# A change to a kernel

A Trainium2 kernel in raw Bass. Each change is traced through the code before it is run; then its result is given, and at the end why.

## The inputs

The reference program's inputs, by name, type and shape:

~~~text
x: float32 [2, 256, 512]
ctx_4096: float32 [2, 512, 512]
L0_attn_Wq: float32 [512, 4096]
L0_attn_bq: float32 [4096]
L0_attn_Wk: float32 [512, 4096]
L0_attn_bk: float32 [4096]
L0_attn_Wv: float32 [512, 4096]
L0_attn_bv: float32 [4096]
L0_attn_Wo: float32 [4096, 512]
L0_attn_bo: float32 [512]
L0_attn_gq: float32 [4096]
L0_attn_gk: float32 [4096]
L0_xattn_x1_scale: float32 [1]
L0_xattn_x1_zp: float32 [1]
L0_xattn_x2_scale: float32 [1]
L0_xattn_x2_zp: float32 [1]
L0_ffn_base_W: float32 [512, 512]
L0_ffn_base_b: float32 [512]
L0_ffn_router_W: float32 [15, 512]
L0_ffn_router_b: float32 [15]
L0_ffn_A: float32 [8, 16, 512]
L0_ffn_B: float32 [8, 512, 16]
L0_ffn_expert_map: int32 [15]
~~~

## The kernel

This version passes the check below. Parts that the changes do not touch are left out, as marked.

~~~python
from contextlib import ExitStack
import concourse.bass as bass
from concourse import mybir
F32 = mybir.dt.float32
F32R = mybir.dt.float32r
BF16 = mybir.dt.bfloat16
I32 = mybir.dt.int32
ALU = mybir.AluOpType
ACT = mybir.ActivationFunctionType
AX = mybir.AxisListType
P = 128
B, S, D = 2, 256, 512
T = B * S
NT = T // P
NC = D // P
SKV = 512
NH, DH = 32, 128
NP = NH // 2
NS = 2 * NH
PW = 2 * DH
INNER = NH * DH
NE, RK, NR = 8, 16, 15
RA = P + NR + 1
EPS_LN, EPS_RMS = 1e-5, 1e-6
ROUND = 12582912.0
MID = 128.0
QMIN, QMAX = 0.0, 255.0
U1 = 2 * NH
def decoder_layer(nc, x, ctx_t, wk, wq, wv, wo, bk, bq, bv, bo, gk, gq, qscal, ra_w, base_b, router_b, bm_w,
                  expert_map, out):
    st = ExitStack()
    with st:
# ... lines 33 to 46 left out
        def here(name, shape, dt, at=None):
            return place(name, shape, dt, at)[0]
        xnt_hi = here("xnt_hi", [P, NC, T], F32R)
        xnt_lo = here("xnt_lo", [P, NC, T], F32R)
        k_all, k_at = place("k_all", [P, NH, T], F32)
        q_all, q_at = place("q_all", [P, NH, T], F32)
        v_hi, vh_at = place("v_hi", [P, 2, NT, PW], F32R)
        v_lo, vl_at = place("v_lo", [P, 2, NT, PW], F32R)
        k_hi, kh_at = place("k_hi", [P, T], F32R)
        k_lo, kl_at = place("k_lo", [P, T], F32R)
# ... lines 57 to 60 left out
        o_hi = here("o_hi", [P, T], F32R)
        o_lo = here("o_lo", [P, T], F32R)
        wo_hi = here("wo_hi", [P, D], F32R)
        wo_lo = here("wo_lo", [P, D], F32R)
        raw, raw_at = place("raw", [P, 4, 512], F32)
# ... lines 66 to 73 left out
        bv_c = here("bv_c", [P, NH], F32)
# ... lines 75 to 91 left out
        acc_k = here("acc_k", [P, T], F32, vh_at + half)
        acc_q = here("acc_q", [P, T], F32, vh_at + half + 2048)
        rkb = here("rkb", [P, T], F32, vl_at + half)
        diag = here("diag", [P, NT, P], F32, vl_at + half + 2048)
        square = here("square", [P, 2, T], F32, pt_at)
        xin = here("xin", [P, NT, D], F32, q_at + (NH - NT) * T * 4)
# ... lines 98 to 111 stand in the diff
        corr = here("corr", [P, B, SKV], F32, q_at + 8 * KS)
        hw = here("hw", [P, NT, P], F32, q_at + 10 * KS)
        ones_b = here("ones_b", [P, P], BF16, q_at + 11 * KS)
        small_at = q_at + 12 * KS
        emf = here("emf", [P, NR], F32, small_at)
        onehot = here("onehot", [P, NE, NR], F32, small_at + 128)
        logit = here("logit", [P, NT, NR], F32, small_at + 1024)
        pr = here("pr", [P, NT, NR], F32, small_at + 1536)
        top8 = here("top8", [P, NT, 8], F32, small_at + 2048)
        cut = here("cut", [P, NT, NR], F32, small_at + 2304)
        kept = here("kept", [P, NT, NR], F32, small_at + 2560)
        spread = here("spread", [P, NT, NE, NR], F32, small_at + 3072)
        gate = here("gate", [P, NT, NE], F32, small_at + 5120)
        fsm = here("fsm", [P, 3 * NT], F32, small_at + 5376)
        cs = here("cs", [P, NT], F32, small_at + 5888)
        cm = here("cm", [P, NT], F32, small_at + 5952)
# ... lines 128 to 137 stand in the diff
        p_v = bank("p_v", [P, 2, PW])
        p_s = bank("p_s", [P, 2, S])
        p_t = bank("p_t", [P, 2, S])
        p_o = bank("p_o", [P, T])
        p_rows = [p_v, p_s, p_t, p_o]
        p_flat = [p_v[:].rearrange("p a b -> p (a b)"), p_s[:].rearrange("p a b -> p (a b)"),
                  p_t[:].rearrange("p a b -> p (a b)"), p_o[:]]
# ... lines 145 to 154 left out
        w_hi_done = sem("w_hi_done")
# ... lines 156 to 169 left out
        scores_ready = sem("scores_ready")
# ... lines 171 to 178 left out
        pv_done = sem("pv_done")
        o_hi_done = sem("o_hi_done")
        o_lo_done = sem("o_lo_done")
# ... lines 182 to 185 left out
        tail_landed = [sem(f"tail_landed{n}") for n in range(8)]
        stored = sem("stored")
        quarter = sem("quarter")
# ... lines 189 to 192 left out
        t_ctxq = sem("t_ctxq")
        t_col = sem("t_col")
        t_corr = sem("t_corr")
# ... lines 196 to 208 left out
        t_hi = sem("t_hi")
        t_lo = sem("t_lo")
# ... lines 211 to 216 left out
        t_onehot = sem("t_onehot")
# ... lines 218 to 233 left out
        def _(sp):
            for t in range(NT):
                sp.dma_start(xin[:, t, :], x[t]).then_inc(x_landed[t], 16)
            for r in range(4):
                sp.dma_start(raw[:, r, :], wk[r]).then_inc(w_landed[r], 16)
            for dst, src in ((bk_c, bk), (bq_c, bq), (bv_c, bv), (g_c, gk), (gq_c, gq)):
                sp.dma_start(dst[:], src).then_inc(const_landed, 16)
            def load_heads(w, i, before):
                for r in range(4):
                    sp.wait_ge(w_lo_dve, before + 4 * i + r - 3)
                    sp.dma_start(raw[:, r, :], w[bass.ds(4 * i + r, 1)].rearrange("a p n -> (a p) n")
                                 ).then_inc(w_landed[r], 16)
            with sp.Fori(1, NH // 4) as i:
                load_heads(wk, i, 0)
            with sp.Fori(0, NH // 4) as i:
                load_heads(wq, i, NH)
            def load_wv(pair, c, n):
                sp.dma_start(raw[:, n, :], wv[bass.ds(2 * pair + c, 1)].rearrange("a p n -> (a p) n")
                             ).then_inc(w_landed[n], 16)
            def load_wo(h):
                sp.dma_start(raw[:, 1, :], wo[bass.ds(h, 1)].rearrange("a p n -> (a p) n")
                             ).then_inc(w_landed[1], 16)
            for n in range(4):
                sp.wait_ge(w_lo_dve, U1 - 3 + n if n < 2 else U1 + n - 1)
                load_wv(n // 2, n % 2, n % 2)
            def pair_loads(p):
                for j in range(4):
                    if isinstance(p, int) and p == 0 and j < 2:
                        sp.wait_ge(w_lo_dve, U1 + 3 + j)
                    else:
                        sp.wait_ge(w_lo_pool, 4 * p + j - 1)
                    if j % 2:
                        load_wo(2 * p + j // 2)
# ... lines 267 to 298 stand in the diff
                pe.wait_ge(t_corr, 1)
            for c in range(NC):
                mm = pe.matmul(p_flat[0], ones_b[:], ctx_q[:, b * NC + c, :], start=(c == 0), stop=(c == NC - 1))
            mm.then_inc(t_col, 1)
        def start_product(pe, t):
            if t >= 2:
                pe.wait_ge(t_tmp, t - 1)
            pe.matmul(p_flat[t % 2], ident[:], corr[:, t // 2, :], start=True, stop=False)
        def transpose_q1(pe, t):
# ... lines 308 to 310 left out
            for c in range(NC):
                mm = pe.transpose(p_flat[2 + t % 2].bitcast(BF16)[:, c * P:(c + 1) * P],
                                  q1[:, t, c * P:(c + 1) * P], ident_b[:])
            mm.then_inc(t_q1t, 1)
        def quant_product(pe, t):
            pe.wait_ge(t_q1t_out, t + 1)
            for c in range(NC):
                pe.matmul(p_flat[t % 2], q1t[:, t, c, :], ctx_q[:, t // 2 * NC + c, :], start=False,
                          stop=(c == NC - 1))
            for c in range(NC):
                mm = pe.matmul(p_flat[2 + t % 2][:, 511:512], q1t[:, t, c, :], ones_b[:, 0:1],
                               start=(c == 0), stop=(c == NC - 1))
            mm.then_inc(t_qq, 1)
        def transpose_x3(pe, t):
            pe.wait_ge(t_xn, t + 1)
            for c in range(NC):
                mm = pe.transpose(acc[t][:, c * P:(c + 1) * P], xn[:, t, c * P:(c + 1) * P], ident[:])
            mm.then_inc(t_x3t, 1)
        def low_rank(pe, t):
            pe.wait_ge(t_x3lo, t + 1)
            if t == 0:
                pe.wait_ge(t_lo, 1)
            hi = ra_hi[:].rearrange("p (c n) -> p c n", c=NC)
            lo = ra_lo[:].rearrange("p (c n) -> p c n", c=NC)
            tt = slice(t * P, (t + 1) * P)
            dst = acc[t][:, 0:RA]
            for c in range(NC):
                pe.matmul(dst, xnt_hi[:, c, tt], hi[:, c, :], start=(c == 0), stop=False)
                pe.matmul(dst, xnt_hi[:, c, tt], lo[:, c, :], start=False, stop=False)
                mm = pe.matmul(dst, xnt_lo[:, c, tt], hi[:, c, :], start=False, stop=(c == NC - 1))
            mm.then_inc(t_ra, 1)
        def base_out(pe, t):
            tt = slice(t * P, (t + 1) * P)
            if t == 0:
                pe.wait_ge(w_lo_pool, NS)
                pe.wait_ge(t_tmp, NT)
            for g in range(2):
                hi, lo = pair_parts(g)
                dst = p_flat[t][:, g * PW:(g + 1) * PW]
                for c in range(NC):
                    pe.matmul(dst, xnt_hi[:, c, tt], hi[:, c, :], start=(g == 0 and c == 0), stop=False,
                              skip_group_check=True)
# ... lines 353 to 355 left out
        def _(pe):
            pe.wait_ge(consts_made, 1)
            for t in range(NT):
                pe.wait_ge(ln_done, t + 1)
                for c in range(NC):
                    mm = pe.transpose(acc[t][:, c * P:(c + 1) * P], xin[:, t, c * P:(c + 1) * P], ident[:])
                mm.then_inc(xt_ready, 1)
            def project(i, r, before):
# ... lines 364 to 369 left out
                for c in range(NC):
                    pe.matmul(acc[n][:], hi[:, c, :], xnt_hi[:, c, :], start=(c == 0), stop=False)
                    pe.matmul(acc[n][:], lo[:, c, :], xnt_hi[:, c, :], start=False, stop=False)
                    mm = pe.matmul(acc[n][:], hi[:, c, :], xnt_lo[:, c, :], start=False, stop=(c == NC - 1))
                mm.then_inc(proj_ready, 1)
            def sum_squares(sums, dst, n):
                pe.wait_ge(summed, n)
                for t in range(NT):
                    mm = pe.matmul(dst[:, t:t + 1], sums[:, t * P:(t + 1) * P], ones[:, 0:1],
                                   start=True, stop=True)
                mm.then_inc(ssq_ready, 1)
# ... lines 381 to 397 left out
            def scores(h, b):
# ... lines 399 to 404 left out
                for a in range(2):
# ... lines 406 to 408 left out
                    mm = pe.matmul(p_s[:, a, :], q_hi[:, qa], k_lo[:, kb], start=False, stop=True)
                mm.then_inc(scores_ready, 1)
            def transpose_probs(s, b):
                pe.wait_ge(p_normed, s + 1)
                for m in range(2):
                    for a in range(2):
                        mm = pe.transpose(p_t[:, m, a * P:(a + 1) * P],
                                          probs[:, b, a, m * P:(m + 1) * P], ident[:])
                mm.then_inc(pt_ready, 1)
            def v_tile(pair, t, par, by, split):
                if t == 0:
                    pe.wait_ge(by, split)
                e = 2 * pair + t // 2
                if t % 2 == 0 and not (isinstance(e, int) and e == 0):
                    pe.wait_ge(v_lo_done, e)
                hi, lo = pair_parts(par)
                tt = slice(t * P, (t + 1) * P)
                for c in range(NC):
                    pe.matmul(p_v[:, t % 2, :], xnt_hi[:, c, tt], hi[:, c, :], start=(c == 0), stop=False)
                    pe.matmul(p_v[:, t % 2, :], xnt_hi[:, c, tt], lo[:, c, :], start=False, stop=False)
                    mm = pe.matmul(p_v[:, t % 2, :], xnt_lo[:, c, tt], hi[:, c, :], start=False,
                                   stop=(c == NC - 1))
# ... lines 431 to 456 stand in the diff
                mm.then_inc(pv_done, 1)
            def pair(p, par, first=False, last=False):
                for j in range(4):
                    b = j % 2
                    h = 2 * p + j // 2
                    s = 2 * h + b
                    if not (last and j == 3):
                        scores(h + b, 1 - b)
                    transpose_probs(s, b)
                    if not last:
                        if first:
# ... lines 468 to 484 stand in the diff
            sum_squares(acc_q, p_flat[2], U1)
            v_tile(0, 2, 0, w_lo_dve, U1 + 2)
# ... lines 487 to 500 stand in the diff
            transpose_q1(pe, 1)
            quant_product(pe, 0)
            quant_product(pe, 1)
            transpose_q1(pe, 2)
            start_product(pe, 2)
            transpose_q1(pe, 3)
            start_product(pe, 3)
            quant_product(pe, 2)
            quant_product(pe, 3)
# ... lines 510 to 521 stand in the diff
            pe.wait_ge(t_hw, 1)
            for t in range(NT):
                mm = pe.transpose(acc[0][:, t * P:(t + 1) * P], hw[:, t, :], ident[:])
            mm.then_inc(t_hwt, 1)
            pe.wait_ge(t_lo, 2)
            pe.wait_ge(t_hwlo, 1)
            for t in range(NT):
                y = p_flat[t]
                pe.matmul(y, hwt_hi[:, t, :], bm_hi[:], start=False, stop=False, skip_group_check=True)
                pe.matmul(y, hwt_lo[:, t, :], bm_hi[:], start=False, stop=False, skip_group_check=True)
                pe.matmul(y, hwt_hi[:, t, :], bm_lo[:], start=False, stop=True, skip_group_check=True
                          ).then_inc(t_y, 1)
        @block.scalar
        def _(act):
            for t in range(NT):
                act.wait_ge(xt_ready, t + 1)
                act.copy(xnt_hi[:, :, t * P:(t + 1) * P], acc[t][:].rearrange("p (c n) -> p c n", c=NC)
                         ).then_inc(xt_hi, 1)
            def weights_hi(i, r, before, landed):
                u = before + 4 * i + r
                act.wait_ge(w_landed[r], 16 * (landed + i + 1))
                if not (isinstance(u, int) and u < 2):
                    act.wait_ge(proj_ready, u - 1)
                act.copy(w_hi[:, r % 2, 0:NC * DH], raw[:, r, :]).then_inc(w_hi_done, 1)
# ... lines 546 to 574 left out
            def pair_weights_hi(n, buf, half_, landed):
                act.wait_ge(w_landed[n], 16 * (NH // 2 + landed))
                act.copy(w_hi[:, buf, half_ * 512:(half_ + 1) * 512], raw[:, n, :]).then_inc(w_hi_done, 1)
            def split_k_hi(h):
                act.copy(k_hi[:], head(k_all, h)).then_inc(kq_hi, 1)
            def split_q_hi(h):
                act.copy(q_hi[:], head(q_all, h)).then_inc(kq_hi, 1)
            def v_half_hi(pair, e, par):
                act.wait_ge(v_ready, 2 * pair + e + 1)
                act.copy(v_hi[:, par, 2 * e:2 * e + 2, :], p_v[:]).then_inc(v_hi_done, 1)
            def exps(h, b):
                s = 2 * h + b
                act.wait_ge(nb_done, s + 1)
                for a in range(2):
                    act.activation(probs[:, b, a, :], p_s[:, a, :], ACT.Exp, bias=nbias[:, b, a:a + 1],
                                   scale=rq_t[:, 2 * b + a:2 * b + a + 1], accum_out=rsum[:, b, a:a + 1]
# ... lines 591 to 596 left out
            pair_weights_hi(0, 0, 0, 1)
            pair_weights_hi(1, 0, 1, 1)
            take(NH // 4 - 1, 2, NH, q_all, bq_c)
            take(NH // 4 - 1, 3, NH, q_all, bq_c)
            pair_weights_hi(0, 1, 0, 2)
            v_half_hi(0, 0, 0)
# ... lines 603 to 608 stand in the diff
                    h = 2 * p + j // 2
                    s = 2 * h + b
                    if b == 0 and not (isinstance(h, int) and h == 0):
                        act.wait_ge(pv_done, 2 * h)
                        act.activation(o_hi[:], p_o[:], ACT.Identity, bias=column(bv_c, h - 1)
                                       ).then_inc(o_hi_done, 1)
                    if b == 0 and not (last and j == 2):
# ... lines 616 to 621 stand in the diff
                        exps(h + b, 1 - b)
                    if b == 1 and not last:
# ... lines 624 to 648 stand in the diff
                               ).then_inc(t_lin, 1)
            def q1_out(t):
                act.wait_ge(t_q1t, t + 1)
                act.copy(q1t[:, t, :, :].rearrange("p c n -> p (c n)"), p_flat[2 + t % 2].bitcast(BF16)[:, 0:D]
                         ).then_inc(t_q1t_out, 1)
            def scaled(t):
                act.wait_ge(t_qq, t + 1)
                act.activation(rsd[:, t:t + 1], p_flat[2 + t % 2][:, 511:512], ACT.Copy, scale=qc[:, 5:6]
                               ).then_inc(t_rsd, 1)
                act.wait_ge(t_rsd, t + 1)
                act.activation(xn[:, t, :], p_flat[t % 2], ACT.Identity, scale=qc[:, 2:3], bias=rsd[:, t:t + 1]
                               ).then_inc(t_tmp, 1)
            def normalise(t):
                act.wait_ge(t_coef, 3 + t)
                act.activation(xn[:, t, :], x_res[:, t, :], ACT.Identity, scale=rstd[:, t:t + 1],
                               bias=cb[:, t:t + 1]).then_inc(t_xn, 1)
            def x3_hi(t):
# ... lines 666 to 675 stand in the diff
                q1_out(t)
            for t in (2, 3):
                linear(t)
            for t in (0, 1):
                scaled(t)
            for t in (2, 3):
# ... lines 682 to 695 left out
            act.copy(hwt_hi[:].rearrange("p t n -> p (t n)"), acc[0][:]).then_inc(t_hwhi, 1)
        @block.gpsimd
        def _(pool):
            made = sem("made")
            pool.memset(ident[:], 0.0).then_inc(made, 1)
            pool.memset(mhalf[:], -0.5).then_inc(made, 1)
            pool.memset(ones[:], 1.0).then_inc(made, 1)
            pool.memset(acc_k[:], 0.0).then_inc(made, 1)
            pool.memset(acc_q[:], 0.0).then_inc(made, 1)
            pool.wait_ge(made, 5)
# ... lines 706 to 713 left out
            def add_square(i, r, before, sums):
# ... lines 715 to 718 left out
                pool.tensor_tensor(sums[:], sums[:], square[:, r % 2, :], ALU.add).then_inc(summed, 1)
            for r in range(4):
                add_square(0, r, 0, acc_k)
            with pool.Fori(1, NH // 4) as i:
# ... lines 723 to 728 left out
            with pool.Fori(1, NH // 4) as i:
                for r in range(4):
                    add_square(i, r, NH, acc_q)
            def chunk_lo(dst, hi, slot, n):
                pool.wait_ge(w_hi_done, U1 + n + 1)
                pool.tensor_tensor(dst, raw[:, slot, :], hi, ALU.subtract).then_inc(w_lo_pool, 1)
            def pair_chunk_lo(buf, half_, slot, n):
                cols = slice(half_ * 512, (half_ + 1) * 512)
                chunk_lo(w_lo[:, buf, cols], w_hi[:, buf, cols], slot, n)
            def split_kq_lo(h):
                pool.wait_ge(kq_hi, 2 * h + 1)
                pool.tensor_tensor(k_lo[:], head(k_all, h), k_hi[:], ALU.subtract).then_inc(kq_lo, 1)
                pool.wait_ge(kq_hi, 2 * h + 2)
# ... lines 742 to 780 stand in the diff
            pool.wait_ge(tail_landed[5], 16)
            for t in range(NT):
                pool.wait_ge(t_xn, t + 1)
                pool.tensor_tensor(x_res[:, t, :], x_res[:, t, :], bb_b[:], ALU.add).then_inc(t_xbb, 1)
        @block.vector
        def _(dve):
            links = 0
            def link(ins):
                nonlocal links
                links += 1
                ins.then_inc(chain, 1)
                dve.wait_ge(chain, links)
            def variance(src, t, ready):
                link(dve.bn_stats(stats[:, t, :], src))
                link(dve.bn_aggr(mv[:, t, :], stats[:, t, :]))
                dve.tensor_scalar(vare[:, t:t + 1], mv[:, t, 1:2], EPS_LN, None, ALU.add).then_inc(ready, 1)
            for t in range(NT):
                dve.wait_ge(x_landed[t], 16)
                variance(xin[:, t, :], t, ln_var)
                if t >= 1:
                    dve.wait_ge(gpow, t)
                    dve.tensor_scalar(xin[:, t - 1, :], xin[:, t - 1, :], mv[:, t - 1, 0:1], rstd[:, t - 1:t],
                                      ALU.subtract, ALU.mult).then_inc(ln_done, 1)
            dve.wait_ge(gpow, NT)
            dve.tensor_scalar(xin[:, NT - 1, :], xin[:, NT - 1, :], mv[:, NT - 1, 0:1], rstd[:, NT - 1:NT],
                              ALU.subtract, ALU.mult).then_inc(ln_done, 1)
            for t in range(NT):
                dve.wait_ge(xt_hi, t + 1)
                tt = slice(t * P, (t + 1) * P)
                dve.tensor_tensor(xnt_lo[:, :, tt], acc[t][:].rearrange("p (c n) -> p c n", c=NC),
                                  xnt_hi[:, :, tt], ALU.subtract).then_inc(xt_lo, 1)
            def weights_lo(i, r, before):
                dve.wait_ge(w_hi_done, before + 4 * i + r + 1)
# ... lines 814 to 816 left out
            def norm_k(i, r):
                h = 4 * i + r
                dve.scalar_tensor_tensor(out=head(k_all, h), in0=head(k_all, h), scalar=column(g_c, h),
                                         in1=rkb[:], op0=ALU.mult, op1=ALU.mult).then_inc(k_normed, 1)
# ... lines 821 to 837 left out
            for t in range(NT):
                dve.tensor_scalar(diag[:, t, :], ident[:], rk_t[:, t:t + 1], None, ALU.mult).then_inc(diag_made, 1)
# ... lines 840 to 848 left out
            def slot_max(h, b):
                s = 2 * h + b
                dve.wait_ge(scores_ready, s + 1)
# ... lines 852 to 863 left out
            def v_half_lo(pair, e, par):
                dve.wait_ge(v_hi_done, 2 * pair + e + 1)
                dve.tensor_tensor(v_lo[:, par, 2 * e:2 * e + 2, :], p_v[:], v_hi[:, par, 2 * e:2 * e + 2, :],
                                  ALU.subtract).then_inc(v_lo_done, 1)
            def out_lo(h):
                dve.wait_ge(o_hi_done, h + 1)
                dve.scalar_tensor_tensor(out=o_lo[:], in0=p_o[:], scalar=column(bv_c, h), in1=o_hi[:],
                                         op0=ALU.add, op1=ALU.subtract).then_inc(o_lo_done, 1)
            def first_pairs_lo(n):
                dve.wait_ge(w_hi_done, U1 + n + 1)
                cols = slice(n % 2 * 512, n % 2 * 512 + 512)
                dve.tensor_tensor(w_lo[:, n // 2, cols], raw[:, n % 2, :], w_hi[:, n // 2, cols], ALU.subtract
                                  ).then_inc(w_lo_dve, 1)
            dve.wait_ge(kq_hi, 2)
            dve.tensor_tensor(k_lo[:], k_all[:, 0, :], k_hi[:], ALU.subtract).then_inc(kq_lo, 1)
            dve.tensor_tensor(q_lo[:], q_all[:, 0, :], q_hi[:], ALU.subtract).then_inc(kq_lo, 1)
            first_pairs_lo(0)
            first_pairs_lo(1)
            first_pairs_lo(2)
            v_half_lo(0, 0, 0)
            mean_squares(p_flat[2], 2)
            first_pairs_lo(3)
            dve.wait_ge(rms_pow, 2)
# ... lines 887 to 893 stand in the diff
                    s = 2 * h + b
                    end = last and j == 3
                    if not end:
# ... lines 897 to 928 stand in the diff
            dve.reciprocal(qc[:, 0:1], qs_b[:, 0:1])
            dve.reciprocal(qc[:, 1:2], qs_b[:, 2:3])
            dve.tensor_tensor(qc[:, 2:3], qs_b[:, 0:1], qs_b[:, 2:3], ALU.mult)
            dve.tensor_scalar(qc[:, 3:4], qs_b[:, 1:2], -1.0, MID, ALU.mult, ALU.add)
            link(dve.tensor_scalar(qc[:, 4:5], qs_b[:, 3:4], -1.0, MID, ALU.mult, ALU.add))
            dve.tensor_tensor(qc[:, 5:6], qc[:, 4:5], qc[:, 2:3], ALU.mult)
# ... lines 935 to 942 stand in the diff
                ins.then_inc(chain, 1)
# ... lines 944 to 957 stand in the diff
            def pair_coefficients(g):
                a = slice(2 * g, 2 * g + 2)
                dve.wait_ge(t_pow, g + 1)
                link(dve.tensor_scalar(cs[:, a], rstd[:, a], qc[:, 0:1], None, ALU.mult))
                link(dve.tensor_tensor(cm[:, a], mv[:, a, 0], cs[:, a], ALU.mult))
                dve.tensor_scalar(cb[:, a], cm[:, a], -1.0, qs_b[:, 1:2], ALU.mult, ALU.add).then_inc(t_coef, 1)
            def quantise(t0):
                n = [0, 0]
                for k in range(2):
                    t = t0 + k
                    dve.wait_ge(t_lin, t + 1)
                    n[k] = later(dve.tensor_scalar(xn[:, t, :], xn[:, t, :], QMIN, QMAX, ALU.max, ALU.min))
                    if k == 1:
                        done(n[0])
                        dve.tensor_scalar(q1[:, t0, :], xn[:, t0, :], ROUND, ROUND + MID, ALU.add, ALU.subtract
                                          ).then_inc(t_q1, 1)
                done(n[1])
                dve.tensor_scalar(q1[:, t0 + 1, :], xn[:, t0 + 1, :], ROUND, ROUND + MID, ALU.add, ALU.subtract
                                  ).then_inc(t_q1, 1)
            def second_sum(t):
                dve.wait_ge(t_tmp, t + 1)
                dve.tensor_tensor(x_res[:, t, :], acc[t][:], xn[:, t, :], ALU.add).then_inc(t_x2, 1)
            def stats3(t):
                dve.wait_ge(t_x2, t + 1)
                return later(dve.bn_stats(stats[:, t, :], x_res[:, t, :]))
            def variance3(t, n):
                done(n)
                link(dve.bn_aggr(mv[:, t, :], stats[:, t, :]))
                dve.tensor_scalar(vare[:, t:t + 1], mv[:, t, 1:2], EPS_LN, None, ALU.add).then_inc(t_var, 1)
            def bias3(t):
                dve.wait_ge(t_pow, 3 + t)
                dve.scalar_tensor_tensor(out=cb[:, t:t + 1], in0=mv[:, t, 0:1], scalar=-1.0,
                                         in1=rstd[:, t:t + 1], op0=ALU.mult, op1=ALU.mult).then_inc(t_coef, 1)
            def x3_lo(t):
                dve.wait_ge(t_x3hi, t + 1)
# ... lines 993 to 1000 stand in the diff
            quantise(2)
            second_sum(0)
            n = stats3(0)
            second_sum(1)
            variance3(0, n)
# ... lines 1006 to 1021 left out
            dve.wait_ge(tail_landed[6], 16)
# ... lines 1023 to 1029 left out
            dve.tensor_tensor(logit[:], logit[:], wide(fsm[:, 0:NT]), ALU.subtract).then_inc(t_sub, 1)
# ... lines 1031 to 1043 left out
            dve.wait_ge(t_onehot, 1)
# ... lines 1045 to 1049 left out
            for t in range(NT):
                ins = dve.scalar_tensor_tensor(out=hw[:, t, :].rearrange("p (e r) -> p e r", e=NE),
# ... lines 1052 to 1054 left out
            ins.then_inc(t_hw, 1)
            dve.wait_ge(t_hwhi, 1)
            dve.tensor_tensor(hwt_lo[:].rearrange("p t n -> p (t n)"), acc[0][:],
                              hwt_hi[:].rearrange("p t n -> p (t n)"), ALU.subtract).then_inc(t_hwlo, 1)
            for t in range(NT):
                dve.wait_ge(t_xbb, t + 1)
                dve.wait_ge(t_y, t + 1)
                dve.tensor_tensor(xn[:, t, :], p_flat[t], x_res[:, t, :], ALU.add).then_inc(t_out, 1)
# ... lines 1063 to 1106 left out
~~~

## The check

Each version is built for the chip and then run in the instruction-level simulator with its race detector on. The run must end, and the outputs must be finite and agree with the reference within bounds. A version can fail by a data race, a semaphore race, a deadlock, NaN or inf, wrong values, a read of memory that it has not written, or a refusal by the build. The simulator fills memory that was never written with NaN and refuses most reads of bytes that still belong to an earlier tile. The race detector takes semaphore waits and drains, with what follows from them, as order. Queue order serves between TensorE's matmuls and transposes, except in the row-tile case below; on another engine it does not order a compute instruction's write after an earlier compute instruction's read, whatever the distance. It also counts as data races, when nothing orders them, two engines on one PSUM bank and 32-partition quadrant, reads included; two matmuls from different row tiles of one tiling mode into one bank and quadrant; and two Pool instructions in which different Q7 cores both read or both write the same 16 partitions, the cores being counted from each operand's start partition. A wait on an engine's compute instruction covers its earlier compute instructions. Most reads of SBUF or PSUM bytes last written under another tensor's name are refused, padding included.

## Change 1, to the kernel above

~~~diff
--- before.py
+++ after.py
@@ -98,14 +98,14 @@
         KS = T * 4
         x_res = here("x_res", [P, NT, D], F32, k_at)
         ctx_f = here("ctx_f", [P, B * NC, SKV], F32, k_at + 4 * KS)
-        ctx_q = here("ctx_q", [P, B * NC, SKV], BF16, k_at + 12 * KS)
+        rb_b = here("rb_b", [P, NR], F32, k_at + 12 * KS)
+        em_i = here("em_i", [P, NR], I32, k_at + 12 * KS + 64)
+        qs_b = here("qs_b", [P, 4], F32, k_at + 12 * KS + 128)
+        bo_b = here("bo_b", [P, D], F32, k_at + 13 * KS)
+        bb_b = here("bb_b", [P, D], F32, k_at + 14 * KS)
+        bm_f = here("bm_f", [P, D], F32, k_at + 15 * KS)
         ra_f = here("ra_f", [P, NC * RA], F32, k_at + 16 * KS)
-        bm_f = here("bm_f", [P, D], F32, k_at + 18 * KS)
-        bo_b = here("bo_b", [P, D], F32, k_at + 19 * KS)
-        bb_b = here("bb_b", [P, D], F32, k_at + 20 * KS)
-        rb_b = here("rb_b", [P, NR], F32, k_at + 21 * KS)
-        em_i = here("em_i", [P, NR], I32, k_at + 21 * KS + 64)
-        qs_b = here("qs_b", [P, 4], F32, k_at + 21 * KS + 128)
+        ctx_q = here("ctx_q", [P, B * NC, SKV], BF16, k_at + 18 * KS)
         xn = here("xn", [P, NT, D], F32, q_at)
         q1 = here("q1", [P, NT, D], BF16, q_at + 4 * KS)
         q1t = here("q1t", [P, NT, NC, P], BF16, q_at + 6 * KS)
@@ -128,10 +128,14 @@
         cb = here("cb", [P, NT], F32, small_at + 6016)
         rsd = here("rsd", [P, NT], F32, small_at + 5632)
         qc = here("qc", [P, 8], F32, small_at + 5760)
-        ra_hi = here("ra_hi", [P, NC * RA], F32R, vh_at)
-        ra_lo = here("ra_lo", [P, NC * RA], F32R, vl_at)
-        bm_hi = here("bm_hi", [P, D], F32R, kh_at)
-        bm_lo = here("bm_lo", [P, D], F32R, kl_at)
+        ra_hi = here("ra_hi", [P, NC * RA], F32R, q_at + 16 * KS)
+        ra_lo = here("ra_lo", [P, NC * RA], F32R, q_at + 18 * KS)
+        bm_hi = here("bm_hi", [P, D], F32R, q_at + 20 * KS)
+        bm_lo = here("bm_lo", [P, D], F32R, q_at + 21 * KS)
+        wo_last_hi = here("wo_last_hi", [P, D], F32R, q_at + 22 * KS)
+        wo_last_lo = here("wo_last_lo", [P, D], F32R, q_at + 23 * KS)
+        o_last_hi = here("o_last_hi", [P, T], F32R, q_at + 24 * KS)
+        o_last_lo = here("o_last_lo", [P, T], F32R, q_at + 25 * KS)
         hwt_hi = here("hwt_hi", [P, NT, P], F32R, qh_at)
         hwt_lo = here("hwt_lo", [P, NT, P], F32R, ql_at)
         acc = [bank(f"acc{t}", [P, D]) for t in range(NT)]
@@ -267,32 +271,32 @@
                     else:
                         load_wv(p + 2, j // 2, 0)
             pair_loads(0)
-            with sp.Fori(1, 11) as p:
+            with sp.Fori(1, 9) as p:
                 pair_loads(p)
-            sp.wait_ge(scores_ready, 2 * 22)
+            sp.wait_ge(scores_ready, 2 * 18)
             sp.dma_start(qs_b[:], qscal.partition_broadcast(P)).then_inc(tail_landed[0], 16)
             half_ctx = B * NC // 2
             sp.dma_start(ctx_f[:, 0:half_ctx, :], ctx_t[:, 0:half_ctx, :]).then_inc(tail_landed[1], 16)
+            pair_loads(9)
+            sp.dma_start(ctx_f[:, half_ctx:, :], ctx_t[:, half_ctx:, :]).then_inc(tail_landed[1], 16)
+            pair_loads(10)
+            sp.dma_start(bo_b[:], bo.partition_broadcast(P)).then_inc(tail_landed[3], 16)
+            for t in range(NT):
+                sp.dma_start(x_res[:, t, :], x[t]).then_inc(tail_landed[3], 16)
             pair_loads(11)
-            sp.dma_start(ctx_f[:, half_ctx:, :], ctx_t[:, half_ctx:, :]).then_inc(tail_landed[1], 16)
-            pair_loads(12)
             sp.dma_start(ra_f[:], ra_w).then_inc(tail_landed[2], 16)
-            sp.dma_start(bo_b[:], bo.partition_broadcast(P)).then_inc(tail_landed[3], 16)
-            for t in range(NT):
-                sp.dma_start(x_res[:, t, :], x[t]).then_inc(tail_landed[3], 16)
-            pair_loads(13)
             sp.dma_start(bm_f[:], bm_w).then_inc(tail_landed[4], 16)
             sp.dma_start(bb_b[:], base_b.partition_broadcast(P)).then_inc(tail_landed[5], 16)
             sp.dma_start(rb_b[:], router_b.partition_broadcast(P)).then_inc(tail_landed[6], 16)
             sp.dma_start(em_i[:], expert_map.partition_broadcast(P)).then_inc(tail_landed[7], 16)
-            pair_loads(14)
-            pair_loads(15)
+            for p in range(12, NP):
+                pair_loads(p)
             for t in range(NT):
                 sp.wait_ge(t_out, t + 1)
                 sp.dma_start(out[t], xn[:, t, :]).then_inc(stored, 16)
             sp.wait_ge(stored, 16 * NT)
         def column_sums(pe, b):
-            pe.wait_ge(t_ctxq, 2 * (b + 1))
+            pe.wait_ge(t_ctxq, NC * (b + 1))
             if b == 0:
                 pe.wait_ge(t_ones, 1)
             else:
@@ -431,26 +435,30 @@
                 if t % 2:
                     mm.then_inc(v_ready, 1)
             def project_out(h, b, first, last):
-                if b == 0:
-                    pe.wait_ge(o_lo_done, h + 1)
+                if b == 0 or last:
+                    pe.wait_ge(o_lo_done, h + 1 + b)
                     pe.wait_ge(w_lo_pool, 2 * h + 2)
+                oh, ol, wh, wl = (o_last_hi, o_last_lo, wo_last_hi, wo_last_lo) if last else (
+                    o_hi, o_lo, wo_hi, wo_lo)
                 for t in (2 * b, 2 * b + 1):
                     tt = slice(t * P, (t + 1) * P)
-                    pe.matmul(acc[t][:], o_hi[:, tt], wo_hi[:], start=first, stop=False, skip_group_check=True)
-                    pe.matmul(acc[t][:], o_lo[:, tt], wo_hi[:], start=False, stop=False, skip_group_check=True)
-                    mm = pe.matmul(acc[t][:], o_hi[:, tt], wo_lo[:], start=False, stop=last,
+                    pe.matmul(acc[t][:], oh[:, tt], wh[:], start=first, stop=False, skip_group_check=True)
+                    pe.matmul(acc[t][:], ol[:, tt], wh[:], start=False, stop=False, skip_group_check=True)
+                    mm = pe.matmul(acc[t][:], oh[:, tt], wl[:], start=False, stop=last,
                                    skip_group_check=True)
                     if last:
                         mm.then_inc(t_acc, 1)
                 if b == 1 and not last:
                     mm.then_inc(wo_used, 1)
-            def probs_v(h, hin, b, par):
+            def probs_v(h, hin, b, par, own_bank=False):
                 s = 2 * h + b
                 pe.wait_ge(pt_lo_done, s + 1)
                 for m in range(2):
                     cols = slice(hin * DH, (hin + 1) * DH)
                     vh, vl = v_hi[:, par, 2 * b + m, cols], v_lo[:, par, 2 * b + m, cols]
                     dst = p_o[:, b * S:(b + 1) * S]
+                    if own_bank:
+                        dst = p_flat[0][:, b * S:(b + 1) * S]
                     pe.matmul(dst, vh, pt_hi[:, m, :], start=(m == 0), stop=False)
                     pe.matmul(dst, vl, pt_hi[:, m, :], start=False, stop=False)
                     mm = pe.matmul(dst, vh, pt_lo[:, m, :], start=False, stop=(m == 1))
@@ -468,17 +476,22 @@
                             v_tile(p + 1, j, 1 - par, w_lo_dve, U1 + 4)
                         else:
                             v_tile(p + 1, j, 1 - par, w_lo_pool, 4 * p - 1)
-                    if not (first and j < 2):
+                    if not (first and j < 2) and not (last and j == 3):
                         project_out(h - 1, b, first=(first and j >= 2), last=False)
+                    if last and j == 2:
+                        project_out(h - 1, 1, first=False, last=False)
                     if last:
                         pe.wait_ge(xb_done, j + 1)
                         pe.matmul(acc[j][:], ident[:], x_res[:, j, :], start=False, stop=False,
                                   skip_group_check=True)
-                        if j == 3:
-                            column_sums(pe, 0)
                     if j == 0:
                         pe.wait_ge(v_lo_done, 2 * p + 2)
-                    probs_v(h, j // 2, b, par)
+                    if last and j % 2 == 0:
+                        column_sums(pe, j // 2)
+                    if last and j == 3:
+                        project_out(NH - 1, 0, False, True)
+                        pe.wait_ge(t_corr, 2)
+                    probs_v(h, j // 2, b, par, own_bank=(last and j == 3))
             v_tile(0, 0, 0, w_lo_dve, U1 + 2)
             v_tile(0, 1, 0, w_lo_dve, U1 + 2)
             scores(0, 0)
@@ -487,14 +500,13 @@
             v_tile(0, 3, 0, w_lo_dve, U1 + 2)
             pe.wait_ge(ssq_out, 2)
             pair(0, 0, first=True)
-            with pe.Fori(0, (NP - 2) // 2) as i:
+            with pe.Fori(0, (NP - 4) // 2) as i:
                 pair(2 * i + 1, 1)
                 pair(2 * i + 2, 0)
+            pair(NP - 3, 1)
+            pair(NP - 2, 0)
             pair(NP - 1, 1, last=True)
-            column_sums(pe, 1)
-            project_out(NH - 1, 0, False, True)
             project_out(NH - 1, 1, False, True)
-            pe.wait_ge(t_corr, 2)
             start_product(pe, 0)
             start_product(pe, 1)
             transpose_q1(pe, 0)
@@ -510,12 +522,12 @@
             transpose_x3(pe, 0)
             transpose_x3(pe, 1)
             low_rank(pe, 0)
+            transpose_x3(pe, 2)
             base_out(pe, 0)
-            transpose_x3(pe, 2)
+            transpose_x3(pe, 3)
             low_rank(pe, 1)
+            low_rank(pe, 2)
             base_out(pe, 1)
-            transpose_x3(pe, 3)
-            low_rank(pe, 2)
             low_rank(pe, 3)
             base_out(pe, 2)
             base_out(pe, 3)
@@ -603,6 +615,15 @@
             pair_weights_hi(1, 1, 1, 2)
             v_half_hi(0, 1, 0)
             exps(0, 0)
+            def column_part(b):
+                act.wait_ge(t_col, b + 1)
+                act.activation(corr[:, b, :], p_flat[0], ACT.Identity, scale=qc[:, 3:4], bias=qc[:, 6:7]
+                               ).then_inc(t_corr, 1)
+            def last_out_hi(b):
+                act.wait_ge(pv_done, NS - 1 + b)
+                cols = slice(b * S, (b + 1) * S)
+                act.activation(o_last_hi[:, cols], (p_o[:] if b == 0 else p_flat[0])[:, cols], ACT.Identity,
+                               bias=bv_c[:, NH - 1:NH]).then_inc(o_hi_done, 1)
             def pair(p, par, last=False):
                 for j in range(4):
                     b = j % 2
@@ -616,6 +637,8 @@
                         act.wait_ge(scores_ready, 2 * h + 2)
                         split_k_hi(h + 1)
                         split_q_hi(h + 1)
+                    if last and j == 3:
+                        last_out_hi(0)
                     act.wait_ge(pt_ready, s + 1)
                     act.copy(pt_hi[:], p_t[:]).then_inc(pt_hi_done, 1)
                     if not (last and j == 3):
@@ -624,25 +647,28 @@
                         v_half_hi(p + 1, j // 2, 1 - par)
                     if b == 1:
                         act.wait_ge(w_landed[1], 16 * (NH // 2 + 3 + 2 * p + j // 2))
-                        if not (isinstance(h, int) and h == 0):
+                        at_end = last and j == 3
+                        if not (isinstance(h, int) and h == 0) and not at_end:
                             act.wait_ge(wo_used, h)
-                        act.copy(wo_hi[:], raw[:, 1, :]).then_inc(w_hi_done, 1)
+                        act.copy(wo_last_hi[:] if at_end else wo_hi[:], raw[:, 1, :]).then_inc(w_hi_done, 1)
                     else:
                         pair_weights_hi(0, par, j // 2, 3 + 2 * p + j // 2)
-                    if last and j == 1:
+                    if last and j in (1, 2):
+                        column_part(j - 1)
+                    if isinstance(p, int) and p == NP - 2 and j == 1:
                         act.wait_ge(tail_landed[2], 16)
                         act.copy(ra_hi[:], ra_f[:]).then_inc(t_hi, 1)
+                    if isinstance(p, int) and p == NP - 2 and j == 3:
+                        act.wait_ge(tail_landed[4], 16)
+                        act.copy(bm_hi[:], bm_f[:]).then_inc(t_hi, 1)
             pair(0, 0)
-            with act.Fori(0, (NP - 2) // 2) as i:
+            with act.Fori(0, (NP - 4) // 2) as i:
                 pair(2 * i + 1, 1)
                 pair(2 * i + 2, 0)
+            pair(NP - 3, 1)
+            pair(NP - 2, 0)
             pair(NP - 1, 1, last=True)
-            act.wait_ge(pv_done, NS)
-            act.activation(o_hi[:], p_o[:], ACT.Identity, bias=bv_c[:, NH - 1:NH]).then_inc(o_hi_done, 1)
-            def column_part(b):
-                act.wait_ge(t_col, b + 1)
-                act.activation(corr[:, b, :], p_flat[0], ACT.Identity, scale=qc[:, 3:4], bias=qc[:, 6:7]
-                               ).then_inc(t_corr, 1)
+            last_out_hi(1)
             def linear(t):
                 act.wait_ge(t_coef, t // 2 + 1)
                 act.activation(xn[:, t, :], acc[t][:], ACT.Identity, scale=cs[:, t:t + 1], bias=cb[:, t:t + 1]
@@ -666,10 +692,6 @@
                 act.wait_ge(t_x3t, t + 1)
                 act.copy(xnt_hi[:, :, t * P:(t + 1) * P], acc[t][:].rearrange("p (c n) -> p c n", c=NC)
                          ).then_inc(t_x3hi, 1)
-            column_part(0)
-            column_part(1)
-            act.wait_ge(tail_landed[4], 16)
-            act.copy(bm_hi[:], bm_f[:]).then_inc(t_hi, 1)
             for t in (0, 1):
                 linear(t)
             for t in (0, 1):
@@ -742,39 +764,50 @@
                 pool.tensor_tensor(q_lo[:], head(q_all, h), q_hi[:], ALU.subtract).then_inc(kq_lo, 1)
             pool.wait_ge(ssq_out, 2)
             pool.tensor_tensor(rq_t[:], ssq[:], mhalf[:], ALU.pow).then_inc(rms_pow, 1)
+            def prepare_ffn(j):
+                if j == 0:
+                    pool.wait_ge(tail_landed[7], 16)
+                    pool.tensor_copy(emf[:], em_i[:]).then_inc(made, 1)
+                elif j == 1:
+                    pool.wait_ge(made, 6)
+                    for e in range(NE):
+                        ins = pool.tensor_scalar(onehot[:, e, :], emf[:], float(e), None, ALU.is_equal)
+                    ins.then_inc(t_onehot, 1)
+                elif j == 2:
+                    pool.wait_ge(t_hi, 1)
+                    pool.tensor_tensor(ra_lo[:], ra_f[:], ra_hi[:], ALU.subtract).then_inc(t_lo, 1)
+                else:
+                    pool.wait_ge(t_hi, 2)
+                    pool.tensor_tensor(bm_lo[:], bm_f[:], bm_hi[:], ALU.subtract).then_inc(t_lo, 1)
             def pair(p, par, last=False):
                 for j in range(4):
                     h = 2 * p + j // 2
                     if j % 2 == 0 and not (last and j == 2):
                         split_kq_lo(h + 1)
-                    if j % 2:
+                    if last and j == 3:
+                        chunk_lo(wo_last_lo[:], wo_last_hi[:], 1, 4 + 4 * p + j)
+                    elif j % 2:
                         chunk_lo(wo_lo[:], wo_hi[:], 1, 4 + 4 * p + j)
                     else:
                         pair_chunk_lo(par, j // 2, 0, 4 + 4 * p + j)
-                    if last:
+                    if isinstance(p, int) and p == NP - 3:
                         if j == 0:
                             pool.memset(ones_b[:], 1.0).then_inc(t_ones, 1)
                             pool.wait_ge(tail_landed[3], 16 * (NT + 1))
                         pool.tensor_tensor(x_res[:, j, :], x_res[:, j, :], bo_b[:], ALU.add).then_inc(xb_done, 1)
+                    if isinstance(p, int) and p == NP - 2:
+                        prepare_ffn(j)
             pair(0, 0)
-            with pool.Fori(0, (NP - 2) // 2) as i:
+            with pool.Fori(0, (NP - 4) // 2) as i:
                 pair(2 * i + 1, 1)
                 pair(2 * i + 2, 0)
+            pair(NP - 3, 1)
+            pair(NP - 2, 0)
             pair(NP - 1, 1, last=True)
-            pool.wait_ge(t_hi, 1)
-            pool.tensor_tensor(ra_lo[:], ra_f[:], ra_hi[:], ALU.subtract).then_inc(t_lo, 1)
             for g in range(2):
                 pool.wait_ge(t_var, g + 1)
                 pool.tensor_tensor(rstd[:, 2 * g:2 * g + 2], vare[:, 2 * g:2 * g + 2], mhalf[:, 0:2], ALU.pow
                                    ).then_inc(t_pow, 1)
-            pool.wait_ge(t_hi, 2)
-            pool.tensor_tensor(bm_lo[:], bm_f[:], bm_hi[:], ALU.subtract).then_inc(t_lo, 1)
-            pool.wait_ge(tail_landed[7], 16)
-            pool.tensor_copy(emf[:], em_i[:]).then_inc(made, 1)
-            pool.wait_ge(made, 6)
-            for e in range(NE):
-                ins = pool.tensor_scalar(onehot[:, e, :], emf[:], float(e), None, ALU.is_equal)
-            ins.then_inc(t_onehot, 1)
             for t in range(NT):
                 pool.wait_ge(t_var, 3 + t)
                 pool.tensor_tensor(rstd[:, t:t + 1], vare[:, t:t + 1], mhalf[:, 0:1], ALU.pow).then_inc(t_pow, 1)
@@ -887,7 +920,24 @@
             slot_max(0, 0)
             v_half_lo(0, 1, 0)
             slot_norm(0, 0)
-            def pair(p, par, last=False):
+            def last_out_lo(b):
+                dve.wait_ge(o_hi_done, NH + b)
+                cols = slice(b * S, (b + 1) * S)
+                dve.scalar_tensor_tensor(out=o_last_lo[:, cols], in0=(p_o[:] if b == 0 else p_flat[0])[:, cols],
+                                         scalar=bv_c[:, NH - 1:NH], in1=o_last_hi[:, cols], op0=ALU.add,
+                                         op1=ALU.subtract).then_inc(o_lo_done, 1)
+            def quantise_ctx(n, step):
+                c = ctx_f[:, n, :]
+                if step == 0:
+                    dve.tensor_scalar(c, c, qc[:, 1:2], qs_b[:, 3:4], ALU.mult, ALU.add).then_inc(quarter, 1)
+                elif step == 1:
+                    dve.wait_ge(quarter, 2 * n + 1)
+                    dve.tensor_scalar(c, c, QMIN, QMAX, ALU.max, ALU.min).then_inc(quarter, 1)
+                else:
+                    dve.wait_ge(quarter, 2 * n + 2)
+                    dve.tensor_scalar(ctx_q[:, n, :], c, ROUND, ROUND + MID, ALU.add, ALU.subtract
+                                      ).then_inc(t_ctxq, 1)
+            def pair(p, par, last=False, ctx_from=None):
                 for j in range(4):
                     b = j % 2
                     h = 2 * p + j // 2
@@ -897,32 +947,22 @@
                         slot_max(h + b, 1 - b)
                     if b == 0 and not (isinstance(h, int) and h == 0):
                         out_lo(h - 1)
-                    if last:
-                        quantise_ctx(j, 0)
+                    if end:
+                        last_out_lo(0)
+                    if ctx_from is not None:
+                        quantise_ctx(ctx_from + j, 0)
                     dve.wait_ge(pt_hi_done, s + 1)
                     dve.tensor_tensor(pt_lo[:], p_t[:], pt_hi[:], ALU.subtract).then_inc(pt_lo_done, 1)
-                    if last:
-                        quantise_ctx(j, 1)
+                    if ctx_from is not None:
+                        quantise_ctx(ctx_from + j, 1)
                     if not end:
                         slot_norm(h + b, 1 - b)
                     if b == 1 and not last:
                         v_half_lo(p + 1, j // 2, 1 - par)
-                    if last:
-                        quantise_ctx(j, 2)
-            def quantise_ctx(j, step):
-                a = slice(2 * j, 2 * j + 2)
-                c = ctx_f[:, a, :]
-                if step == 0:
-                    dve.tensor_scalar(c, c, qc[:, 1:2], qs_b[:, 3:4], ALU.mult, ALU.add).then_inc(quarter, 1)
-                elif step == 1:
-                    dve.wait_ge(quarter, 2 * j + 1)
-                    dve.tensor_scalar(c, c, QMIN, QMAX, ALU.max, ALU.min).then_inc(quarter, 1)
-                else:
-                    dve.wait_ge(quarter, 2 * j + 2)
-                    dve.tensor_scalar(ctx_q[:, a, :], c, ROUND, ROUND + MID, ALU.add, ALU.subtract
-                                      ).then_inc(t_ctxq, 1)
+                    if ctx_from is not None:
+                        quantise_ctx(ctx_from + j, 2)
             pair(0, 0)
-            with dve.Fori(0, (NP - 2) // 2) as i:
+            with dve.Fori(0, (NP - 4) // 2) as i:
                 pair(2 * i + 1, 1)
                 pair(2 * i + 2, 0)
             dve.wait_ge(tail_landed[0], 16)
@@ -935,8 +975,9 @@
             link(dve.scalar_tensor_tensor(out=qc[:, 6:7], in0=qc[:, 4:5], scalar=float(D), in1=qc[:, 3:4],
                                           op0=ALU.mult, op1=ALU.mult))
             dve.wait_ge(tail_landed[1], 32)
+            pair(NP - 3, 1, ctx_from=0)
+            pair(NP - 2, 0, ctx_from=4)
             pair(NP - 1, 1, last=True)
-            out_lo(NH - 1)
             def later(ins):
                 nonlocal links
                 links += 1
@@ -944,14 +985,15 @@
                 return links
             def done(n):
                 dve.wait_ge(chain, n)
-            def pair_variance(g):
-                t0 = 2 * g
-                for t in (t0, t0 + 1):
+            def pair_stats(g):
+                for t in (2 * g, 2 * g + 1):
                     dve.wait_ge(t_acc, t + 1)
                     n = later(dve.bn_stats(stats[:, t, :], acc[t][:]))
-                done(n - 1)
+                return n
+            def pair_variance(g, n):
+                t0 = 2 * g
+                done(n)
                 later(dve.bn_aggr(mv[:, t0, :], stats[:, t0, :]))
-                done(n)
                 done(later(dve.bn_aggr(mv[:, t0 + 1, :], stats[:, t0 + 1, :])))
                 dve.tensor_scalar(vare[:, t0:t0 + 2], mv[:, t0:t0 + 2, 1], EPS_LN, None, ALU.add
                                   ).then_inc(t_var, 1)
@@ -993,8 +1035,11 @@
                 tt = slice(t * P, (t + 1) * P)
                 dve.tensor_tensor(xnt_lo[:, :, tt], acc[t][:].rearrange("p (c n) -> p c n", c=NC),
                                   xnt_hi[:, :, tt], ALU.subtract).then_inc(t_x3lo, 1)
-            pair_variance(0)
-            pair_variance(1)
+            n = pair_stats(0)
+            last_out_lo(1)
+            pair_variance(0, n)
+            n = pair_stats(1)
+            pair_variance(1, n)
             pair_coefficients(0)
             quantise(0)
             pair_coefficients(1)
~~~

### Trace

1. Hunks in order.
- Layout: the landing buffers move inside the k_all area, `ctx_q` to `k_at + 18 * KS`. `ra_hi/lo` and `bm_hi/lo` move to q_all heads 16 to 21, and new `wo_last_*` and `o_last_*` take heads 22 to 25.
- SP: `Fori(1, 9)`, wait `2 * 18`, tail loads reordered.
- PE: `column_sums` waits `NC * (b + 1)`; `project_out` has last operands; `probs_v` gets `own_bank`; column sums and half of the last projection enter the last pair; loops shrink to 6 trips; the x3 and low-rank order changes.
- ACT: `column_part`, `last_out_hi`, `ra_hi` and `bm_hi` copies move into pairs.
- Pool: `prepare_ffn` in pair 14, bias add in pair 13.
- DVE: `last_out_lo`, `quantise_ctx` over eight chunks, `pair_stats` split off.

2. Layout in units of KS = 2048 bytes. `x_res` 0-4, `ctx_f` (8 x 2048) 4-12, the small ones in 12, `bo_b` 13, `bb_b` 14, `bm_f` 15, `ra_f` (576 x 4 = 2304 bytes) 16-17.125, `ctx_q` (8 x 1024) 18-22. On the q side `ra_hi` is 16-17.125, `ra_lo` 18-19.125, then single units 20 to 25. `xn` to `small_at` ends below 15. Nothing overlaps, and 26 is under 32 heads.

3. Do the early DMAs overwrite live K heads? SP waits `scores_ready` 36, which is slot 35, head 17, b=1. The DMAs touch units 0 to 17.125, so heads 0 to 17 only. The splits of those heads feed those scores through `kq_hi` and `kq_lo`; the waits inside `scores` are left out. Can SP hang there? `scores(17, 1)` is issued in PE pair 8 at j=2; its earlier v_tile waits `w_lo_pool` at 31, and `pair_loads(8)` has already been issued. Nothing needs `pair_loads(9)`, so no cycle.

4. `ctx_q` covers K heads 18 to 21. DVE first writes it in pair 13 after `slot_max(26, 1)`, so those heads are consumed. `qc` lies in q head 14 and is now written after pair 12, when head 26 has scores. The DVE waits `tail_landed[0]` 16 before it and `tail_landed[1]` 32 after it; the second context DMA sits behind `pair_loads(9)` only. Both counts are full ones, which the Trainium skill's DMA page requires for landed data.

5. Trips. `Fori(0, 6)` gives pairs 1,2 to 11,12 on each engine; then 13 (par 1), 14 (par 0), 15 (par 1). Context chunks: n=0..3 in pair 13, 4..7 in pair 14. `quarter` reaches 2n+1 after step 0 and 2n+2 after step 1, exactly what the waits name. `t_ctxq` ends at 8 against waits 4 and 8.

6. Pool in pair 13: `ones_b` goes into q head 11, after `split_kq_lo(27)` waited for ACT's reads. The wait 80 on `tail_landed[3]` matches one `bo_b` and four `x_res` DMAs, which follow `pair_loads(10)`. It closes. In pair 14, j=0 writes `emf`, j=1 waits `made` 6, then builds `onehot`.

7. Can `prepare_ffn(2)` or (3) block the loop? (2) waits `t_hi` 1, raised by ACT at the end of pair 14 j=1. ACT there needs `wo_used` 28, from `project_out(27, 1)`, which needs `w_lo_pool` 56, reached at the end of pool pair 13. (3) waits `t_hi` 2, from ACT's j=3, which needs `wo_used` 29: `project_out(28, 0)` waits `w_lo_pool` 58, reached by pool j=1, and `scores(30, 0)` needs the head-30 split that pool did at j=2 before its wait. The pool's own j=3 chunk precedes the wait. SP's `pair_loads(14)` at j=3 waits 58 too. No cycle. The targets, q heads 16 to 21, are long past their splits.

8. Last PE pair, p=15. At j=0: `project_out(29, 0)` waits `o_lo_done` 30, `x_res` goes into acc[0], then `v_lo_done` 32, then `column_sums(0)` writes `p_flat[0]`, the v bank. All 32 v halves have been read by ACT and DVE, so the bank is free. ACT reads it in `column_part(0)` at j=1.
 At j=2: `project_out(30, 0)` waits `o_lo_done` 31 and `w_lo_pool` 62, then both halves run, the second raising `wo_used`. `column_sums(1)` waits `t_corr` 1, which orders its write after ACT's read. Then `probs_v` fills `p_o[:, 0:256]` and `pv_done` is 63.

9. At j=3: could ACT and PE wait for each other? PE transposes slot 63, adds `x_res` to acc[3], and waits `o_lo_done` 31+1+0 = 32. ACT, after `column_part(1)` in j=2 (`t_col` 2 already raised before `probs_v`), runs `last_out_hi(0)` on `pv_done` 63, making `o_hi_done` 32. DVE `last_out_lo(0)` waits NH + 0 = 32 and raises `o_lo_done` to 32. `w_lo_pool` 64 needs `wo_last_hi`, which ACT writes after `pt_ready` 64, raised before PE's wait. It is satisfiable.

10. Is there a bank conflict between the last P·V and the reads of `p_o`? `own_bank` sends it to `p_flat[0][:, 256:512]`, bank p_v, after `pe.wait_ge(t_corr, 2)`. ACT has finished with that bank by then. `last_out_hi(1)` waits `pv_done` 64 and reads columns 256 to 511 only; `last_out_lo(1)` waits `o_hi_done` 33. ACT and DVE reads of p_o and p_v are each chained, so the read-against-read collision in the Trainium skill's PSUM page does not arise.

11. `project_out(31, 1)` waits 31+1+1 = 33. DVE runs `pair_stats(0)` first, needing `t_acc` 2, already raised by `project_out(31, 0)`; so `last_out_lo(1)` is reached. PE then writes acc[2] and acc[3] while DVE reads acc[0] and acc[1]. `start_product(0)` overwrites `p_flat[0]` after the wait for 33, which covers DVE's read; p_o's DVE read is covered by 32. Zero regions are per bank, so the `start` in the v bank spares the open acc groups.

12. Operands: `wo_last_*` and `o_last_*` are F32R in SBUF, written whole or by matching column halves before use. The pool ops touch SBUF only. `wo_last_hi` has no earlier PE reader, so the skipped `wo_used` wait costs nothing. `raw` slot 1 is still released through `w_lo_pool`.

13. DVE chain: `pair_variance(g, n)` waits for the later of two in-order bn_stats, then for both bn_aggr through the last one. `o_lo_done` in between uses another semaphore. It closes.

14. Tail order: `transpose_x3(2)` and (3) come earlier. Each waits `t_xn` t+1, which follows DVE's `second_sum(t)` reading acc[t]. A hang needs `normalise(3)` or its inputs to depend on `low_rank(1)`; ACT lines 682 to 695 and DVE lines 1006 to 1021 are left out. The printed logit work on DVE follows the hidden block and the `tail_landed[6]` wait. `base_out(0)` still waits `t_tmp` 4 and `w_lo_pool` 64; `low_rank(0)` still waits `t_lo` 1, raised by ra first.

15. Weighing: no fault was found. The riskiest new access is the last P·V into the v bank, closed by `pe.wait_ge(t_corr, 2)` before it and `o_lo_done` 33 after it. The residual risk is the tail reorder against unseen lines. The forecast is a pass.

Verdict before the run: it passes the check (chance of passing: 84 in 100).

### Result

The version passed the check.

## Why change 1 passed

A near version read memory that it had not written, or went out of bounds:

~~~text
RuntimeError: Attempt to read data for sbuf tensor wo_last_lo_132 (id: 89) accessed memory that's potentially conflicting with
  - q_all_52 (line 46, 
~~~

From that version to this one:

~~~diff
--- before.py
+++ after.py
@@ -785,5 +785,7 @@
                     if j % 2 == 0 and not (last and j == 2):
                         split_kq_lo(h + 1)
-                    if j % 2:
+                    if last and j == 3:
+                        chunk_lo(wo_last_lo[:], wo_last_hi[:], 1, 4 + 4 * p + j)
+                    elif j % 2:
                         chunk_lo(wo_lo[:], wo_hi[:], 1, 4 + 4 * p + j)
                     else:
~~~

The easiest place to break is the last output projection, which now reads new buffers. `project_out` with `last` takes `o_last_hi, o_last_lo, wo_last_hi, wo_last_lo`, and the two weight tiles sit at `q_at + 22 * KS` and `q_at + 23 * KS`, over old heads of `q_all`. ACT writes the high part through `wo_last_hi[:] if at_end else wo_hi[:]`. Pool writes the low part only through `chunk_lo(wo_last_lo[:], wo_last_hi[:], 1, 4 + 4 * p + j)` under `if last and j == 3`.

The near version lacks that branch. Pool's last chunk then takes `wo_lo[:], wo_hi[:]` and still raises `w_lo_pool` to 64, so PE's wait is met although nothing wrote `wo_last_lo`. Its bytes were last written as `q_all`, which is what the message names. The deciding rule comes from the check: most reads of SBUF or PSUM bytes last written under another tensor's name are refused, and this one was.

In the passing version the write covers the whole tile and its increment is the 64th, the value `pe.wait_ge(w_lo_pool, 2 * h + 2)` asks for at head 31. The `o_last` tiles are filled in halves of 256 columns, gated by `o_lo_done` 32 and 33. What the near version would compute on a chip was not run; from the code, it would use stale bytes as the low weights.

The trace in hindsight. Step 12 covers the near fault: it holds the new F32R tiles to be written before use, though it does not quote Pool's `wo_last_lo` line. Steps 8 to 11 close the bank and wait risks. One claim in step 11 is false: "PE then writes acc[2] and acc[3] while DVE reads acc[0] and acc[1]". `project_out(31, 1)` waits for `o_lo_done` 33, raised by `last_out_lo(1)`, which DVE issues after `pair_stats(0)`, and a wait on an engine's compute instruction covers its earlier compute instructions. Those reads are finished by then. Step 3 rested partly on the hidden waits inside `scores`, step 14 on the hidden ACT and DVE lines; the pass settles both for the simulator.

To carry over. When the last trip of a pipeline is moved to its own buffers, list for each new name every instruction that writes it, on every engine involved. A semaphore count that is still met does not show that the right buffer was written.
